# A change to a kernel

A Trainium2 kernel in raw Bass. Each change is traced through the code before it is run; then its result is given, and at the end why.

## The inputs

The reference program's inputs, by name, type and shape:

~~~text
x: float32 [8, 512, 256]
ctx_768: float32 [8, 512, 192]
g_xattn: float32 [1]
g_ffn: float32 [1]
L0_xattn_Wq: float32 [256, 256]
L0_xattn_bq: float32 [256]
L0_xattn_Wk: float32 [192, 256]
L0_xattn_bk: float32 [256]
L0_xattn_Wv: float32 [192, 256]
L0_xattn_bv: float32 [256]
L0_xattn_Wo: float32 [256, 256]
L0_xattn_bo: float32 [256]
L0_ffn_gate_weight: float32 [8, 256]
L0_ffn_w1: float32 [8, 1024, 256]
L0_ffn_b1: float32 [8, 1024]
L0_ffn_w2: float32 [8, 256, 1024]
L0_ffn_b2: float32 [8, 256]
~~~

## The kernel

This version passes the check below. Parts that the changes do not touch are left out, as marked.

~~~python
from contextlib import ExitStack
import concourse.bass as bass
from concourse import mybir
F32 = mybir.dt.float32
F32R = mybir.dt.float32r
I32 = mybir.dt.int32
ALU = mybir.AluOpType
ACT = mybir.ActivationFunctionType
AX_X = mybir.AxisListType.X
P = 128
BATCH, SEQ, DIM = 8, 512, 256
CTX = 192
TOKENS = BATCH * SEQ
HEADS, HDIM = 16, 16
CLAMP = 10000.0
EXPERTS, HIDDEN = 8, 1024
EPS = 1e-5
KEPT_FROM = 4 * 256 * 6 - 1
KT = DIM // P
TT = SEQ // P
GROUP = 4
GROUPS = HEADS // GROUP
VW = HDIM + 1
ROWS = 1 + 3 * HDIM
KEPT = 1 + 2 * HDIM
# ... lines 26 to 31 stand in the diff
    eng.wait_ge(sem, value)
class Names:
    def __init__(self, nc, ctx):
        self.nc, self.ctx = nc, ctx
    def sb(self, name, shape, dt=F32, side=None):
        return self.ctx.enter_context(self.nc.sbuf_tensor(name, shape, dt, side=side))
    def ps(self, name, shape):
        return self.ctx.enter_context(self.nc.psum_tensor(name, shape, F32))
    def sem(self, name):
        return self.ctx.enter_context(self.nc.semaphore(name))
def flat(tile):
    return tile[:].rearrange("p a b -> p (a b)")
# ... lines 44 to 68 stand in the diff
        ps_k = n.ps("ps_k", [P, KT, SEQ])
        ps_v = n.ps("ps_v", [P, TT, DIM])
        zeroed = n.sem("a_zeroed")
        const_rows_set = n.sem("a_const_rows_set")
        consts_moved = n.sem("a_consts_moved")
        fills_zeroed = n.sem("a_fills_zeroed")
# ... lines 75 to 81 stand in the diff
        bq_ready = n.sem("a_bq_ready")
        eps_set = n.sem("a_eps_set")
        stats_done = n.sem("a_stats_done")
# ... lines 85 to 88 left out
        xT_ready = n.sem("a_xT_ready")
        q_in_psum = n.sem("a_q_in_psum")
        k_in_psum = n.sem("a_k_in_psum")
        v_in_psum = n.sem("a_v_in_psum")
        q_full_ready = n.sem("a_q_full_ready")
        k_full_ready = n.sem("a_k_full_ready")
        hi_done = n.sem("a_hi_done")
# ... lines 96 to 105 stand in the diff
                pair(bb, False)
# ... lines 107 to 129 stand in the diff
                b = bb * 2 + p
                for name, tile, ready in (("k", k_hl[p], k_split), ("q", q_hl[p], q_split)):
                    sp.wait_ge(ready, b + 1)
                    rows = scratch[name][bass.ds(b, 1)].rearrange("a (k h r) t -> h r (a k) t", k=KT, r=KEPT)
                    for part in range(2):
                        for k in range(KT):
                            sp.dma_start(rows[:, 1 + part * HDIM:1 + (part + 1) * HDIM, k], tile[:, part, k].bitcast(F32)).then_inc(stored[p], 16)
            def store_v(bb, p):
                b = bb * 2 + p
# ... lines 139 to 147 stand in the diff
            with sp.Fori(0, BATCH // 2 - 1) as bb:
                for p in range(2):
                    load_x(bb + 1, p)
                    store_qk(bb, p)
                    load_ctx(bb + 1, p)
                    store_v(bb, p)
            sp.wait_ge(fills_zeroed, 1)
            sp.wait_ge(consts_moved, 48)
            sp.wait_ge(stored[0], STORES)
            for g in range(GROUPS - 1):
                load_qk(sp, scratch, keep, 0, g, first_loaded)
# ... lines 159 to 171 stand in the diff
            for p in range(2):
                pool.memset(ctx_t[p][rest:rest + 1, 1, :], 1.0).then_inc(ones_set, 1)
            pool.wait_ge(ones_set, 2)
            pool.memset(keep["ident"][:], 0.0).then_inc(ident_set, 1)
            pool.wait_ge(ident_set, 1)
# ... lines 177 to 195 stand in the diff
                wait(pe, xT_ready, b)
                for k in range(KT):
                    for t in range(TT):
                        mm = pe.transpose(ps_x[:, k, t * P:(t + 1) * P], xn[p][:, t, k * P:(k + 1) * P], keep["ident"][:])
# ... lines 200 to 226 stand in the diff
                    project(bb, p)
                    if not (last and p == 1):
# ... lines 229 to 241 stand in the diff
                act.wait_ge(stats_done, b * 4 + 4)
                act.activation(std[:], meanvar[:, 1, :], ACT.Sqrt, bias=eps[:, 0:1]).then_inc(std_done, 1)
            def take_x(bb, p):
# ... lines 245 to 251 stand in the diff
                wait(act, k_split, b)
                act.activation(k_full[:], ps_k[:], ACT.Copy).then_inc(k_full_ready, 1)
                act.wait_ge(q_in_psum, b + 1)
                wait(act, q_split, b)
# ... lines 256 to 261 stand in the diff
                    if more:
                        root(bb + p, 1 - p)
# ... lines 264 to 277 stand in the diff
                dve.tensor_tensor(hl[:, 1], full[:], hl[:, 0].bitcast(F32), ALU.subtract).then_inc(done, 1)
            def layer_norm(bb, p):
                b = bb * 2 + p
# ... lines 281 to 286 left out
                for t in range(TT):
                    ins = dve.tensor_scalar(xn[p][:, t, :], x_t[p][:, t, :], meanvar[:, 0, t:t + 1], rstd[:, t:t + 1],
                                            ALU.subtract, ALU.mult)
                ins.then_inc(xn_ready, 1)
            def take(bb, p):
                b = bb * 2 + p
                wait(dve, stored[p], bb * STORES)
                dve.wait_ge(k_full_ready, b + 1)
# ... lines 295 to 309 stand in the diff
                              ("k", keep["k_st"][g], ((0, 1 + HDIM), (1, KEPT)))):
        src = scratch[name][bass.ds(b, 1)].rearrange("a (g k h r) t -> (a g) h r k t", g=GROUPS, k=2, h=2)
        for half in range(2):
            row = half * 64 + 64 - ROWS
            for lo, hi in pieces:
                to = dst[row:row + hi - lo, :, :] if name == "q" else dst[row:row + hi - lo, half:GROUP:2, :]
                sp.dma_start(to.bitcast(F32), src[g, half, lo:hi]).then_inc(loaded, 16)
                row += hi - lo
def mean_variance(dve, tiles, stats, meanvar, done, b):
    size = tiles[0].shape[-1]
    for t, tile in enumerate(tiles):
# ... lines 321 to 324 left out
    dve.tensor_tensor(mean, stats[:, :, 1], stats[:, :, 4], ALU.add)
    dve.tensor_tensor(diff, stats[:, :, 1], stats[:, :, 4], ALU.subtract)
    dve.tensor_tensor(dev, stats[:, :, 2], stats[:, :, 5], ALU.add).then_inc(done, 1)
    dve.wait_ge(done, b * 4 + 2)
    dve.tensor_scalar(mean, mean, 0.5, None, ALU.mult)
    dve.tensor_scalar(dev, dev, 1.0 / size, None, ALU.mult)
    dve.scalar_tensor_tensor(out=diff, in0=diff, scalar=0.25, in1=diff, op0=ALU.mult, op1=ALU.mult).then_inc(done, 1)
    dve.wait_ge(done, b * 4 + 3)
    dve.tensor_tensor(var, dev, diff, ALU.add).then_inc(done, 1)
def reciprocal_root(dve, std, var, newton, done, b):
# ... lines 335 to 337 left out
    dve.tensor_tensor(square, first, first, ALU.mult).then_inc(done, 1)
    dve.wait_ge(done, b * 5 + 2)
    dve.scalar_tensor_tensor(out=scaled, in0=var, scalar=EPS, in1=square, op0=ALU.add, op1=ALU.mult).then_inc(done, 1)
    dve.wait_ge(done, b * 5 + 3)
    dve.tensor_scalar(square, scaled, -0.5, 1.5, ALU.mult, ALU.add).then_inc(done, 1)
    dve.wait_ge(done, b * 5 + 4)
    dve.tensor_tensor(result, first, square, ALU.mult).then_inc(done, 1)
# ... lines 345 to 376 left out
def build_attend(nc, io, scratch, keep):
    with ExitStack() as ctx:
        n_ = Names(nc, ctx)
        ident = keep["ident"]
        q_st, k_st, wo = keep["q_st"], keep["k_st"], keep["wo"]
        v_st = [n_.sb(f"v_st{i}", [P, TT, GROUP, VW]) for i in range(GROUPS)]
        bo_gated = n_.sb("bo_gated", [P, DIM])
        low = n_.sb("low", [P, 2, GROUP * TT])
        low_rows = n_.sb("low_rows", [GROUP * TT, P], F32R)
        probs_T = [keep["w_raw"][:].rearrange("p (j q) -> p j q", j=GROUP)]
# ... lines 387 to 389 left out
        attn = n_.sb("attn", [P, TT, DIM])
        attn_T = n_.sb("attn_T", [P, KT, SEQ])
        x_res = n_.sb("x_res", [P, TT, DIM])
        fits = n_.sb("fits", [P, 3, GROUP * TT])
        xn = n_.sb("xn_b", [P, TT, DIM])
        stats = n_.sb("stats_b", [P, TT, 6])
        moments = n_.sb("moments_b", [P, 10, TT])
        exponent, quarter, half, one = (n_.sb(name, [P, TT]) for name in ("exponent", "quarter", "half", "one"))
        gw_raw = n_.sb("gw_raw", [P, KT, EXPERTS])
        logits_T = n_.sb("logits_T", [P, SEQ])
# ... lines 400 to 405 stand in the diff
        ps_m = n_.ps("ps_m", [P, SEQ])
        consts_set = n_.sem("b_consts_set")
        bo_loaded = n_.sem("b_bo_loaded")
        bo_ready = n_.sem("b_bo_ready")
# ... lines 410 to 429 left out
        gw_loaded = n_.sem("b_gw_loaded")
        gw_hi_done = n_.sem("b_gw_hi_done")
        gw_ready = n_.sem("b_gw_ready")
        o_zeroed = n_.sem("b_o_zeroed")
# ... lines 434 to 449 left out
        def _(sp):
            def load_group(b, g):
# ... lines 452 to 457 left out
                sp.dma_start(v_st[g][:].rearrange("p t h w -> p t (h w)"),
                             src[:, :, g * GROUP * VW:(g + 1) * GROUP * VW]).then_inc(v_loaded[g], 16)
# ... lines 460 to 465 left out
            def batch(b):
# ... lines 467 to 473 left out
                if exists(b):
                    wait(sp, in_psum["x2T"], b * KT)
                    wait(sp, xn_ready, b * 2)
                    sp.dma_start(x_res[:], io["x"][bass.ds(b * SEQ, SEQ), :].rearrange("(t p) d -> p t d", p=P)).then_inc(x_loaded, 16)
            for g in range(GROUPS - 1):
                sp.sem_inc(qk_loaded[g], 128)
            sp.dma_start(gw_raw[:], io["gwT"].rearrange("(k p) e -> p k e", p=P)).then_inc(gw_loaded, 16)
            load_group(0, 0)
            sp.dma_start(bo_gated[:], io["bo"].rearrange("(a n) -> a n", a=1).to_broadcast([P, DIM])).then_inc(bo_loaded, 16)
# ... lines 483 to 488 stand in the diff
        @block.gpsimd
        def _(pool):
            pool.memset(fits[:], 0.0).then_inc(consts_set, 1)
            pool.memset(gw[:].bitcast(F32), 0.0).then_inc(consts_set, 1)
# ... lines 493 to 499 stand in the diff
                first = b * 9
                pool.wait_ge(stats_done, b * 2 + 2)
                wait(pool, xn_ready, b * 2)
                pool.tensor_tensor(diff, stats[:, :, 1], stats[:, :, 4], ALU.subtract)
                pool.tensor_tensor(dev, stats[:, :, 2], stats[:, :, 5], ALU.add)
                pool.tensor_tensor(root, stats[:, :, 1], stats[:, :, 4], ALU.add).then_inc(moment_done, 1)
                pool.wait_ge(moment_done, first + 1)
                pool.tensor_tensor(square, diff, diff, ALU.mult)
                pool.tensor_scalar(spread, dev, 1.0 / DIM, EPS, ALU.mult, ALU.add)
                pool.tensor_scalar(mean, root, 0.5, 0.0, ALU.mult, ALU.add).then_inc(moment_done, 1)
                pool.wait_ge(moment_done, first + 2)
                pool.tensor_tensor(diff, square, quarter[:], ALU.mult).then_inc(moment_done, 1)
                pool.wait_ge(moment_done, first + 3)
                pool.tensor_tensor(var, spread, diff, ALU.add).then_inc(moment_done, 1)
# ... lines 514 to 516 left out
                pool.tensor_tensor(root_2, root, root, ALU.mult).then_inc(moment_done, 1)
                pool.wait_ge(moment_done, first + 6)
                pool.tensor_tensor(scaled, root_2, var, ALU.mult).then_inc(moment_done, 1)
                pool.wait_ge(moment_done, first + 7)
                pool.tensor_tensor(root_2, one[:], scaled, ALU.subtract)
                pool.tensor_tensor(spread, root, half[:], ALU.mult).then_inc(moment_done, 1)
                pool.wait_ge(moment_done, first + 8)
                pool.tensor_tensor(dev, root_2, spread, ALU.mult).then_inc(moment_done, 1)
                pool.wait_ge(moment_done, first + 9)
                pool.tensor_tensor(rstd, root, dev, ALU.add).then_inc(rstd_done, 1)
            with pool.Fori(0, BATCH) as b:
                pool.wait_ge(x_loaded, b * 16 + 16)
                pool.tensor_tensor(x_res[:], x_res[:], bo_gated[:].rearrange("p (a d) -> p a d", a=1)
                                   .to_broadcast([P, TT, DIM]), ALU.add).then_inc(x_biased, 1)
                reciprocal_root(b)
        @block.tensor
        def _(pe):
# ... lines 534 to 591 left out
            def gate_logits(b, i):
                pe.wait_ge(taken["xnT"], b * KT + KT)
                parts = [(x, k) for k in range(KT) for x in (x_hi, x_lo)]
# ... lines 595 to 612 left out
            def batch(b):
                for g in range(GROUPS):
                    ahead = group_after(b, g, 2)
                    for k in range(TT):
# ... lines 617 to 631 left out
                            scores(*ahead, k, 2)
                        if exists(b):
                            scores_T(b, g, k, 3)
# ... lines 635 to 663 stand in the diff
                    wait(dve, in_psum["low"], group_no(b, g) - 1)
                    wait(dve, lows_checked, group_no(b, g) - 1)
                dve.wait_ge(scores_in_psum, 2 * n + u + 1)
                at = (j % 2) * 2 * TT + (j // 2) * TT + 2 * u
                dve.tensor_reduce(low[:, g % 2, at:at + 2], ps_s[u][:], AX_X, ALU.min).then_inc(low_done, 1)
            def check_lows(b, g):
                dve.wait_ge(low_done, group_no(b, g) * 2 * GROUP + 2 * GROUP)
                wait(dve, lows_checked, group_no(b, g))
                dve.scalar_tensor_tensor(out=fits[:, 0, :], in0=low[:, g % 2, :], scalar=FITS, in1=fits[:, 0, :],
                                         op0=ALU.is_le, op1=ALU.add)
                dve.scalar_tensor_tensor(out=fits[:, 1, :], in0=low[:, g % 2, :], scalar=-FITS, in1=fits[:, 1, :],
                                         op0=ALU.is_ge, op1=ALU.add).then_inc(lows_checked, 1)
            def normalise(b, i):
# ... lines 677 to 682 left out
                dve.reciprocal(recip[:], heads[:, :, :, HDIM]).then_inc(recip_done, 1)
# ... lines 684 to 687 left out
                dve.tensor_tensor(attn[:, :, i * GROUP * HDIM:(i + 1) * GROUP * HDIM].rearrange("p t (j d) -> p t j d", j=GROUP),
                                  heads[:, :, :, 0:HDIM],
                                  recip[:].rearrange("p t (j a) -> p t j a", a=1).to_broadcast([P, TT, GROUP, HDIM]),
                                  ALU.mult).then_inc(taken["out"], 1)
            def add_residual(b, i):
# ... lines 693 to 695 left out
                part = x_res[:, 2 * i:2 * i + 2, :]
                dve.scalar_tensor_tensor(out=part, in0=ps_m[:].rearrange("p (t d) -> p t d", t=2),
                                         scalar=keep["tanh_g"][:, 0:1], in1=part,
                                         op0=ALU.mult, op1=ALU.add).then_inc(taken["y"], 1)
# ... lines 700 to 714 left out
            def split(b, i):
# ... lines 716 to 718 left out
                dve.tensor_tensor(x_lo[:, i, at], ps_m[:], x_hi[:, i, at].bitcast(F32), ALU.subtract).then_inc(taken["xnT"], 1)
            def keep_logits(b, i):
                dve.wait_ge(in_psum["pick"], b + 1)
                dve.tensor_scalar(logits[:, :, bass.ds(b * TT, TT)], ps_m[:, 0:TT * EXPERTS].rearrange("p (t e) -> p e t", t=TT),
                                  1.0, None, ALU.mult).then_inc(taken["pick"], 1)
# ... lines 724 to 756 left out
            dve.tensor_reduce(fits_sum[:], fits[:].rearrange("p a n -> p (a n)"), AX_X, ALU.add).then_inc(fits_summed, 1)
# ... lines 758 to 760 left out
        def _(act):
            def exps(b, g, k, heads):
# ... lines 763 to 765 left out
                for j in heads:
                    act.wait_ge(t_in_psum, n * GROUP + j + 1)
                    act.activation(probs_T[k][:, j, :], ps_t[j % 2][:], ACT.Exp, scale=-1.0).then_inc(exp_done, 1)
            def copy_out(b, g):
                act.wait_ge(pv_done, quad_no(b, g, TT - 1) + 1)
                wait(act, in_psum["out"], group_no(b, g))
                act.activation(o_sb[:], ps_o[:], ACT.Copy).then_inc(o_copied, 1)
            def take_lows(b, i):
# ... lines 774 to 776 left out
                act.activation(low_rows[:], ps_m[0:GROUP * TT, 0:P], ACT.Copy, scale=-1.0).then_inc(taken["low"], 1)
            def take_rows(b, i):
                act.wait_ge(in_psum["rows"], b * KT + i + 1)
                wait(act, in_psum["y"], b * 2)
                act.activation(attn_T[:, i, :], ps_m[:], ACT.Copy).then_inc(taken["rows"], 1)
            def take_x2(b, i):
                if isinstance(b, int):
                    act.wait_ge(in_psum["x2T"], b * KT + i + 1)
                act.activation(out_T[:, i, bass.ds(b * SEQ, SEQ)], ps_m[:], ACT.Copy).then_inc(taken["x2T"], 1)
            def take_hi(b, i):
                if isinstance(b, int):
                    act.wait_ge(in_psum["xnT"], b * KT + i + 1)
                act.activation(x_hi[:, i, bass.ds(b * SEQ, SEQ)], ps_m[:], ACT.Copy).then_inc(hi_done, 1)
            def take_logits(b, i):
                act.wait_ge(in_psum["logits"], b + 1)
                wait(act, in_psum["pick"], b)
                act.activation(logits_T[:], ps_m[:], ACT.Copy).then_inc(taken["logits"], 1)
# ... lines 794 to 842 left out
        self.before = b * (PER_BATCH // 2) + at // 2
        self.order = b * PER_BATCH + at
def build_attend_clipped(nc, io, scratch, keep):
    with ExitStack() as ctx:
        n_ = Names(nc, ctx)
# ... lines 848 to 851 left out
        wo = n_.sb("g_wo", [P, GROUPS, DIM])
# ... lines 853 to 864 left out
        zeroed = n_.sem("g_zeroed")
# ... lines 866 to 883 left out
        def _(sp):
            clip = sp.value_load(keep["clip_flag"][0:1, 0:1], min_val=0, max_val=1)
            with sp.If(clip > 0):
                sp.wait_ge(zeroed, 5)
                for j in range(GROUP):
                    sp.dma_start(wo[32 * j:32 * j + HDIM, :, :],
                                 io["Wo"].rearrange("(g h d) n -> h d g n", g=GROUPS, h=GROUP)[j]).then_inc(wo_loaded, 16)
                sp.dma_start(wo[HDIM:HDIM + 1, 0, :], io["bo"].rearrange("(a n) -> a n", a=1)).then_inc(wo_loaded, 16)
# ... lines 892 to 926 left out
        def _(pool):
# ... lines 928 to 934 left out
        def _(pe):
# ... lines 936 to 1020 left out
        def _(dve):
            clip = dve.value_load(keep["clip_flag"][0:1, 0:1], min_val=0, max_val=1)
            with dve.If(clip > 0):
# ... lines 1024 to 1048 left out
                def add_residual(b, units):
                    dve.wait_ge(x_loaded, b * 16 + 16)
                    for i, u in enumerate(units):
                        dve.wait_ge(unit_in_psum, u.order + 1)
                        part = x_res[:, 2 * i:2 * i + 2, :]
# ... lines 1054 to 1078 left out
        def _(act):
# ... lines 1080 to 1123 left out
LEAD = 2
# ... lines 1125 to 1131 left out
def build_experts(nc, io, scratch, keep):
    with ExitStack() as ctx:
        n = Names(nc, ctx)
        ident = keep["ident"]
        x_hi, x_lo, out_T, gw, pick, logits = (keep[name] for name in ("x_hi", "x_lo", "out_T", "gw", "pick", "logits"))
        w_raw, raw_loaded = keep["w_raw"][:], keep["raw_loaded"]
# ... lines 1138 to 1146 left out
        gate = [n.sb(f"gate{i}", [P, SEQ]) for i in range(2)]
# ... lines 1148 to 1154 left out
        zero = n.sb("zero_c", [P, 1])
# ... lines 1156 to 1177 left out
        consts_set = n.sem("c_consts_set")
# ... lines 1179 to 1204 left out
        w_hi_done = n.sem("d_w_hi_done")
# ... lines 1206 to 1230 left out
        def _(sp):
# ... lines 1232 to 1290 left out
        def _(pool):
# ... lines 1292 to 1298 left out
            def split(e, p, half, skip=0):
# ... lines 1300 to 1303 left out
                raw = first_w2 if half == 1 and isinstance(e, int) and e == 0 else w_raw
                hi, lo, raw = weight_views(p, half, raw, slice(skip, HT))
# ... lines 1306 to 1317 left out
        def _(pe):
# ... lines 1319 to 1351 left out
            def first(e, p, c, j):
                pe.wait_ge(gelu_done, tile_no(e, c, j) + 1)
                at = slice(j * P, (j + 1) * P)
                parts = [(w, x, k) for k in range(KT)
# ... lines 1356 to 1439 left out
        def _(act):
            act.wait_ge(consts_set, 6)
            act.sem_inc(gelu_done, RING)
            clip = act.value_load(keep["clip_flag"][0:1, 0:1], min_val=0, max_val=1)
            with act.If(clip > 0):
                with act.Fori(0, BATCH) as b:
# ... lines 1446 to 1449 left out
                    act.activation(logits_T[:], ps_l[:, 0, :], ACT.Copy).then_inc(logits_T_ready, 1)
                    act.activation(out_T[:, :, bass.ds(b * SEQ, SEQ)], ps_x2, ACT.Copy).then_inc(x2T_kept, 1)
# ... lines 1452 to 1462 left out
            for c in range(SEARCH + 1):
                for j in range(HT):
# ... lines 1465 to 1467 left out
                    if c == SEARCH and j == LEAD:
                        act.wait_ge(gates_in_psum, 1)
                        act.activation(gates_T[:].rearrange("p h t -> p (h t)"), ps_h[:, 0, 0:2 * P], ACT.Copy).then_inc(gates_T_ready, 1)
# ... lines 1471 to 1473 left out
            def expert(e, p, loads):
                act.wait_ge(bias_loaded[p], loads * 32)
# ... lines 1476 to 1483 left out
        def _(dve):
            dve.wait_ge(consts_set, 6)
            clip = dve.value_load(keep["clip_flag"][0:1, 0:1], min_val=0, max_val=1)
            with dve.If(clip > 0):
# ... lines 1488 to 1499 left out
                def split(b):
                    at = bass.ds(b * SEQ, SEQ)
                    dve.wait_ge(turned, b + 1)
                    dve.tensor_scalar(x_hi[:, :, at], ps_xn, 1.0, None, ALU.mult).then_inc(hi_done, 1)
                    dve.wait_ge(hi_done, b + 1)
                    dve.tensor_tensor(x_lo[:, :, at], ps_xn, x_hi[:, :, at].bitcast(F32), ALU.subtract).then_inc(lo_done, 1)
                def keep_logits(b):
                    dve.wait_ge(picked, b + 1)
                    dve.tensor_scalar(logits[:, :, bass.ds(b * TT, TT)],
                                      ps_l[:, 1, 0:TT * EXPERTS].rearrange("p (t e) -> p e t", t=TT),
                                      1.0, None, ALU.mult).then_inc(logits_kept, 1)
# ... lines 1511 to 1522 left out
            def split_lead(half, raw):
                hi, lo, raw = weight_views(0, half, raw, slice(0, LEAD))
                dve.wait_ge(raw_loaded[half], 16)
                dve.tensor_copy(hi, raw).then_inc(lead_hi_done, 1)
                dve.wait_ge(lead_hi_done, half + 1)
                dve.tensor_tensor(lo, raw, hi.bitcast(F32), ALU.subtract).then_inc(lead_ready, 1)
# ... lines 1529 to 1536 left out
            def split_lo(at, j):
                dve.wait_ge(h_hi_done, at + 1)
                dve.tensor_tensor(h_lo[:, j % RING, :], gelu[:, j % GELUS, :], h_hi[:, j % RING, :].bitcast(F32),
                                  ALU.subtract).then_inc(h_ready, 1)
# ... lines 1541 to 1544 left out
            dve.tensor_scalar(below[:], logits[:], 0.0, None, ALU.is_lt, ALU.add, accum_out=count[:]).then_inc(counted, 1)
# ... lines 1546 to 1552 left out
            dve.tensor_scalar(sign[:], negative[:], -2.0, 1.0, ALU.mult, ALU.add).then_inc(sign_set, 1)
            dve.tensor_scalar(rank[:], negative[:], float(total - 1 - 2 * KEPT_FROM), float(KEPT_FROM),
                              ALU.mult, ALU.add).then_inc(sign_set, 1)
            split_lo(LEAD, LEAD)
            dve.wait_ge(sign_set, 2)
            dve.tensor_scalar(signed[:], logits[:], sign[:, 0:1], None, ALU.mult).then_inc(candidate_set, 1)
            def search_round(i, slot):
# ... lines 1560 to 1566 left out
                dve.tensor_scalar(change[:], ps_h[:, slot, 0:1], rank[:, 0:1], bit[:, 0:1], ALU.is_gt, ALU.mult).then_inc(sums_read, 1)
# ... lines 1568 to 1578 left out
            dve.tensor_tensor(kth[:], candidate[:].bitcast(F32), sign[:], ALU.mult).then_inc(gate_step, 1)
            dve.wait_ge(gate_step, 1)
            dve.scalar_tensor_tensor(out=below[:], in0=logits[:], scalar=kth[:, 0:1], in1=logits[:],
                                     op0=ALU.is_ge, op1=ALU.mult).then_inc(gate_step, 1)
            dve.wait_ge(gate_step, 2)
            dve.tensor_scalar(signed[:], below[:], keep["tanh_g"][:, 1:2], None, ALU.mult).then_inc(gates_ready, 1)
            def add_chunk(e, p, c, s, order=None):
# ... lines 1586 to 1594 left out
                part = out_T[:, :, bass.ds(c * SEQ, SEQ)]
                dve.tensor_tensor(part, part, gated[:], ALU.add).then_inc(added, 1)
            def add_early(c, order):
# ... lines 1598 to 1604 left out
                part = out_T[:, :, c * SEQ:(c + 1) * SEQ]
                dve.tensor_tensor(part, part, early[c][:], ALU.add).then_inc(added, 1)
# ... lines 1607 to 1631 left out
            expert(EXPERTS - 1, 1)
            add_chunk(EXPERTS - 1, 1, BATCH - 1, 1)
def build(nc, io):
    with ExitStack() as ctx:
        n = Names(nc, ctx)
        keep = {"ident": n.sb("ident", [P, P]), "tanh_g": n.sb("tanh_g", [P, 2]), "clip_flag": n.sb("clip_flag", [P, 1], I32)}
        def scratch_of(name, shape):
            return nc.dram_tensor(name, shape, F32).ap()
        scratch = {
            "q": scratch_of("q_scratch", (BATCH, HEADS * KEPT, SEQ)),
            "k": scratch_of("k_scratch", (BATCH, HEADS * KEPT, SEQ)),
            "v": scratch_of("v_scratch", (BATCH, P, TT * HEADS * VW)),
            "x2": scratch_of("x2_scratch", (TOKENS, DIM)),
            "gates": scratch_of("gates_scratch", (EXPERTS * BATCH, SEQ)),
        }
        keep["w_raw"] = n.sb("w_raw", [P, KT * HIDDEN], F32, "right")
        keep["raw_loaded"] = [n.sem(f"w{i}_raw_loaded") for i in (1, 2)]
        assert GROUP * SEQ == KT * HIDDEN == HT * DIM
        with ExitStack() as loads_ctx:
            loads = Names(nc, loads_ctx)
# ... lines 1652 to 1657 stand in the diff
            keep["out_T"] = n.sb("out_T_acc", [P, KT, TOKENS])
            keep["gw"] = n.sb("gw", [P, KT, P], F32R)
            keep["pick"] = n.sb("pick", [P, EXPERTS])
            keep["logits"] = n.sb("logits", [P, EXPERTS, TILES])
            build_attend(nc, io, scratch, keep)
        build_attend_clipped(nc, io, scratch, keep)
        scratch["x2"] = scratch["x2"].rearrange("(b s) d -> b (s d)", b=BATCH)
        build_experts(nc, io, scratch, keep)
def kernel(**inputs):
# ... lines 1667 to 1670 left out
    attn = {w: a[f"L0_xattn_{w}"] for w in ("Wq", "bq", "Wk", "bk", "Wv", "bv", "Wo", "bo")}
    arrays = {
        "x": a["x"].reshape(TOKENS, DIM),
        "ctxT": a["ctx_768"].transpose(0, 2, 1),
        "g_xattn": a["g_xattn"],
        "g_ffn": a["g_ffn"],
        **attn,
        "bq": attn["bq"].reshape(KT, P).T,
# ... lines 1679 to 1685 left out
    io, feeds = {}, {}
    for name, array in arrays.items():
        feeds[f"in_{name}"] = np.ascontiguousarray(array)
        io[name] = nc.dram_tensor(f"in_{name}", array.shape, mybir.dt.from_np(array.dtype), kind="ExternalInput").ap()
    io["out_T"] = nc.dram_tensor("out_T", (DIM, TOKENS), F32, kind="ExternalOutput").ap()
# ... lines 1691 to 1693 left out
~~~

## The check

Each version is built for the chip and then run in the instruction-level simulator with its race detector on. The run must end, and the outputs must be finite and agree with the reference within bounds. A version can fail by a data race, a semaphore race, a deadlock, NaN or inf, wrong values, a read of memory that it has not written, or a refusal by the build. The simulator fills memory that was never written with NaN and refuses most reads of bytes that still belong to an earlier tile.

## Change 1, to the kernel above

~~~diff
--- before.py
+++ after.py
@@ -26,6 +26,7 @@
 FITS = CLAMP - 104.0
 SUM_LEAST = 0.01
 HT = HIDDEN // P
+STORES = 16 * (2 * 2 * KT + 1)
 def wait(eng, sem, value):
     if isinstance(value, int) and value <= 0:
         return
@@ -44,25 +45,26 @@
 def build_project(nc, io, scratch, keep):
     with ExitStack() as ctx:
         n = Names(nc, ctx)
-        wq = n.sb("wq", [P, KT, DIM])
-        wk = n.sb("wk", [P, KT, DIM])
-        wv = n.sb("wv", [P, KT, DIM])
+        q_hl, k_hl = ([n.sb(f"{name}_hl{i}", [P, 2, KT, SEQ], F32R) for i in range(2)] for name in ("q", "k"))
+        v_out = [n.sb(f"v_out{i}", [P, TT, HEADS, VW]) for i in range(2)]
+        w_raw, w_hi, w_lo = ({w: n.sb(f"{w}_{part}", [P, KT, DIM], dt) for w in ("wk", "wq", "wv")}
+                             for part, dt in (("raw", F32), ("hi", F32R), ("lo", F32R)))
+        zero = n.sb("zero_a", [P, 1])
         bq = n.sb("bq_col", [P, KT])
         bq_scaled = n.sb("bq_scaled", [P, KT])
         gates_in = n.sb("gates_in", [P, 2])
         eps = n.sb("eps_a", [P, 1])
         x_t = [n.sb(f"x_t{i}", [P, TT, DIM]) for i in range(2)]
         ctx_t = [n.sb(f"ctx_t{i}", [P, KT, SEQ]) for i in range(2)]
+        ctx_hi, ctx_lo = ([n.sb(f"ctx_{part}{i}", [P, KT, SEQ], F32R) for i in range(2)] for part in ("hi", "lo"))
         stats = n.sb("stats_a", [P, TT, 6])
         meanvar = n.sb("meanvar_a", [P, 4, TT])
         std = n.sb("std_a", [P, TT])
         newton = n.sb("newton_a", [P, 4, TT])
         xn = [n.sb(f"xn_a{i}", [P, TT, DIM]) for i in range(2)]
-        xn_T = n.sb("xn_T", [P, KT, SEQ])
+        xn_hi, xn_lo = (n.sb(f"xn_{part}", [P, KT, SEQ], F32R) for part in ("hi", "lo"))
         q_full = n.sb("q_full", [P, KT, SEQ])
         k_full = n.sb("k_full", [P, KT, SEQ])
-        q_hl, k_hl = ([n.sb(f"{name}_hl{i}", [P, 2, KT, SEQ], F32R) for i in range(2)] for name in ("q", "k"))
-        v_out = [n.sb(f"v_out{i}", [P, TT, HEADS, VW]) for i in range(2)]
         const_rows = n.sb("const_rows", [P, 2, SEQ])
         ps_x = n.ps("ps_x", [P, KT, SEQ])
         ps_q = n.ps("ps_q", [P, KT, SEQ])
@@ -75,7 +77,12 @@
         first_loaded = n.sem("a_first_loaded")
         ones_set = n.sem("a_ones_set")
         ident_set = n.sem("a_ident_set")
-        w_loaded = n.sem("a_w_loaded")
+        w_loaded = {w: n.sem(f"a_{w}_loaded") for w in w_raw}
+        w_hi_done = n.sem("a_w_hi_done")
+        w_split = n.sem("a_w_split")
+        ctx_hi_done = n.sem("a_ctx_hi_done")
+        ctx_split = n.sem("a_ctx_split")
+        xn_hi_done = n.sem("a_xn_hi_done")
         small_loaded = n.sem("a_small_loaded")
         x_loaded = [n.sem(f"a_x_loaded{i}") for i in range(2)]
         ctx_loaded = [n.sem(f"a_ctx_loaded{i}") for i in range(2)]
@@ -96,10 +103,9 @@
         q_split = n.sem("a_q_split")
         k_split = n.sem("a_k_split")
         v_ready = n.sem("a_v_ready")
-        stored = [n.sem(f"a_stored{i}") for i in range(2)]
+        stored = keep["stored"]
         block = ctx.enter_context(nc.Block())
         rest = CTX - P
-        STORES = 16 * (2 * 2 * KT + 1)
         def pairs(eng, pair):
             pair(0, False)
             with eng.Fori(1, BATCH // 2 - 1) as bb:
@@ -107,23 +113,13 @@
             pair(BATCH // 2 - 1, True)
         @block.sync
         def _(sp):
-            sp.dma_start(gates_in[:, 0:1], io["g_xattn"].rearrange("(a b) -> a b", a=1).to_broadcast([P, 1])).then_inc(small_loaded, 16)
-            sp.dma_start(gates_in[:, 1:2], io["g_ffn"].rearrange("(a b) -> a b", a=1).to_broadcast([P, 1])).then_inc(small_loaded, 16)
-            sp.dma_start(bq[:], io["bq"]).then_inc(small_loaded, 16)
-            sp.dma_start(wq[:], io["Wq"].rearrange("(k p) n -> p k n", p=P)).then_inc(w_loaded, 16)
-            sp.dma_start(keep["wo"][:], io["Wo"].rearrange("(k p) n -> p k n", p=P)).then_inc(consts_moved, 16)
-            sp.wait_ge(zeroed, 2)
-            for w, w_in, b_in in ((wk, "Wk", "bk"), (wv, "Wv", "bv")):
-                sp.dma_start(w[:, 0, :], io[w_in][0:P, :]).then_inc(w_loaded, 16)
-                sp.dma_start(w[0:rest, 1, :], io[w_in][P:CTX, :]).then_inc(w_loaded, 16)
-                sp.dma_start(w[rest:rest + 1, 1, :], io[b_in].rearrange("(a n) -> a n", a=1)).then_inc(w_loaded, 16)
             def load_x(bb, p):
                 b = bb * 2 + p
                 wait(sp, xn_ready, b - 1)
                 sp.dma_start(x_t[p][:], io["x"][bass.ds(b * SEQ, SEQ), :].rearrange("(t p) d -> p t d", p=P)).then_inc(x_loaded[p], 16)
             def load_ctx(bb, p):
                 b = bb * 2 + p
-                wait(sp, v_in_psum, b - 1)
+                wait(sp, ctx_split, b - 1)
                 sp.dma_start(ctx_t[p][:, 0, :], io["ctxT"][bass.ds(b, 1), 0:P, :].rearrange("a c t -> (a c) t")).then_inc(ctx_loaded[p], 16)
                 sp.dma_start(ctx_t[p][0:rest, 1, :], io["ctxT"][bass.ds(b, 1), P:CTX, :].rearrange("a c t -> (a c) t")).then_inc(ctx_loaded[p], 16)
             def store_qk(bb, p):
@@ -139,9 +135,22 @@
                 sp.wait_ge(v_ready, b + 1)
                 sp.dma_start(scratch["v"][bass.ds(b, 1), :, :].rearrange("a p n -> p (a n)"),
                              v_out[p][:].rearrange("p t h w -> p (t h w)")).then_inc(stored[p], 16)
-            for p in range(2):
-                load_x(0, p)
-                load_ctx(0, p)
+            def load_with_bias(w, w_in, b_in):
+                sp.dma_start(w_raw[w][:, 0, :], io[w_in][0:P, :]).then_inc(w_loaded[w], 16)
+                sp.dma_start(w_raw[w][0:rest, 1, :], io[w_in][P:CTX, :]).then_inc(w_loaded[w], 16)
+                sp.dma_start(w_raw[w][rest:rest + 1, 1, :], io[b_in].rearrange("(a n) -> a n", a=1)).then_inc(w_loaded[w], 16)
+            load_x(0, 0)
+            sp.wait_ge(zeroed, 2)
+            load_with_bias("wk", "Wk", "bk")
+            load_ctx(0, 0)
+            sp.dma_start(w_raw["wq"][:], io["Wq"].rearrange("(k p) n -> p k n", p=P)).then_inc(w_loaded["wq"], 16)
+            for i, gate in enumerate(("g_xattn", "g_ffn")):
+                sp.dma_start(gates_in[:, i:i + 1], io[gate].rearrange("(a b) -> a b", a=1).to_broadcast([P, 1])).then_inc(small_loaded, 16)
+            sp.dma_start(bq[:], io["bq"]).then_inc(small_loaded, 16)
+            load_with_bias("wv", "Wv", "bv")
+            load_x(0, 1)
+            load_ctx(0, 1)
+            sp.dma_start(keep["wo"][:], io["Wo"].rearrange("(k p) n -> p k n", p=P)).then_inc(consts_moved, 16)
             sp.wait_ge(const_rows_set, 2)
             for i, name in enumerate(("q", "k")):
                 sp.dma_start(scratch[name].rearrange("b (h r) t -> (b h) r t", r=KEPT)[:, 0, :], const_rows[:, i, :]).then_inc(consts_moved, 16)
@@ -159,13 +168,11 @@
             for p in range(2):
                 store_qk(BATCH // 2 - 1, p)
                 store_v(BATCH // 2 - 1, p)
-            for p in range(2):
-                sp.wait_ge(stored[p], STORES * BATCH // 2)
             sp.wait_ge(first_loaded, 128 * (GROUPS - 1))
         @block.gpsimd
         def _(pool):
-            pool.memset(wk[rest:P, 1, :], 0.0).then_inc(zeroed, 1)
-            pool.memset(wv[rest:P, 1, :], 0.0).then_inc(zeroed, 1)
+            for w in ("wk", "wv"):
+                pool.memset(w_raw[w][rest:P, 1, :], 0.0).then_inc(zeroed, 1)
             for p in range(2):
                 pool.memset(ctx_t[p][rest:P, 1, :], 0.0).then_inc(zeroed, 1)
             pool.wait_ge(zeroed, 4)
@@ -177,19 +184,46 @@
             pool.affine_select(out=keep["ident"][:], in_=keep["ident"][:], compare_op=ALU.not_equal, fill=1.0,
                                base=0, pattern=[[-1, P]], channel_multiplier=1).then_inc(ident_set, 1)
             pool.wait_ge(ident_set, 2)
+            pool.memset(zero[:], 0.0).then_inc(ones_set, 1)
+            pool.wait_ge(ones_set, 3)
+            def split_weights(i, w, loads):
+                pool.wait_ge(w_loaded[w], loads * 16)
+                pool.tensor_tensor(w_hi[w][:], w_raw[w][:], zero[:].rearrange("p (a b) -> p a b", a=1).to_broadcast([P, KT, DIM]),
+                                   ALU.add).then_inc(w_hi_done, 1)
+                pool.wait_ge(w_hi_done, i + 1)
+                pool.tensor_tensor(w_lo[w][:], w_raw[w][:], w_hi[w][:].bitcast(F32), ALU.subtract).then_inc(w_split, 1)
+            def split_ctx(bb, p):
+                b = bb * 2 + p
+                pool.wait_ge(ctx_loaded[p], bb * 32 + 32)
+                wait(pool, v_in_psum, b - 1)
+                pool.tensor_tensor(ctx_hi[p][:], ctx_t[p][:], zero[:].rearrange("p (a b) -> p a b", a=1).to_broadcast([P, KT, SEQ]),
+                                   ALU.add).then_inc(ctx_hi_done, 1)
+                pool.wait_ge(ctx_hi_done, b + 1)
+                pool.tensor_tensor(ctx_lo[p][:], ctx_t[p][:], ctx_hi[p][:].bitcast(F32), ALU.subtract).then_inc(ctx_split, 1)
+            split_weights(0, "wk", 3)
+            split_ctx(0, 0)
+            split_weights(1, "wq", 1)
+            split_weights(2, "wv", 3)
             for p in range(2):
                 pool.memset(v_out[p][:], 1.0).then_inc(ones_set, 1)
+            split_ctx(0, 1)
             for i in range(2):
                 pool.memset(const_rows[:, i, :], float(i)).then_inc(const_rows_set, 1)
             for s in range(GROUPS):
                 pool.memset(keep["q_st"][s][:].bitcast(F32), 0.0)
                 ins = pool.memset(keep["k_st"][s][:].bitcast(F32), 0.0)
             ins.then_inc(fills_zeroed, 1)
+            with pool.Fori(1, BATCH // 2) as bb:
+                for p in range(2):
+                    split_ctx(bb, p)
         @block.tensor
         def _(pe):
             pe.wait_ge(ident_set, 2)
-            pe.wait_ge(ones_set, 2)
-            pe.wait_ge(w_loaded, 16 * 7)
+            def product(out, w, x):
+                parts = [(a, b, k) for k in range(KT) for a, b in ((0, 0), (0, 1), (1, 0))]
+                for i, (a, b, k) in enumerate(parts):
+                    mm = pe.matmul(out, w(a, k), x(b, k), start=(i == 0), stop=(i == len(parts) - 1))
+                return mm
             def turn(bb, p):
                 b = bb * 2 + p
                 pe.wait_ge(xn_ready, b + 1)
@@ -200,27 +234,24 @@
                 mm.then_inc(xT_in_psum, 1)
             def project(bb, p):
                 b = bb * 2 + p
-                pe.wait_ge(ctx_loaded[p], bb * 32 + 32)
+                pe.wait_ge(ctx_split, b + 1)
                 wait(pe, k_full_ready, b)
+                wk, wq = ((w_hi[w], w_lo[w]) for w in ("wk", "wq"))
+                ctx_parts, xn_parts = (ctx_hi[p], ctx_lo[p]), (xn_hi, xn_lo)
                 for m in range(KT):
-                    for k in range(KT):
-                        mm = pe.matmul(ps_k[:, m, :], wk[:, k, m * P:(m + 1) * P], ctx_t[p][:, k, :],
-                                       start=(k == 0), stop=(k == KT - 1))
+                    mm = product(ps_k[:, m, :], lambda a, k: wk[a][:, k, m * P:(m + 1) * P], lambda a, k: ctx_parts[a][:, k, :])
                 mm.then_inc(k_in_psum, 1)
                 pe.wait_ge(xT_ready, b + 1)
                 wait(pe, q_full_ready, b * 2)
                 for m in range(KT):
-                    for k in range(KT):
-                        mm = pe.matmul(ps_q[:, m, :], wq[:, k, m * P:(m + 1) * P], xn_T[:, k, :],
-                                       start=(k == 0), stop=(k == KT - 1))
+                    mm = product(ps_q[:, m, :], lambda a, k: wq[a][:, k, m * P:(m + 1) * P], lambda a, k: xn_parts[a][:, k, :])
                 mm.then_inc(q_in_psum, 1)
             def values(bb, p):
                 b = bb * 2 + p
                 wait(pe, v_ready, b)
+                ctx_parts, wv = (ctx_hi[p], ctx_lo[p]), (w_hi["wv"], w_lo["wv"])
                 for t in range(TT):
-                    for k in range(KT):
-                        mm = pe.matmul(ps_v[:, t, :], ctx_t[p][:, k, t * P:(t + 1) * P], wv[:, k, :],
-                                       start=(k == 0), stop=(k == KT - 1))
+                    mm = product(ps_v[:, t, :], lambda a, k: ctx_parts[a][:, k, t * P:(t + 1) * P], lambda a, k: wv[a][:, k, :])
                 mm.then_inc(v_in_psum, 1)
             def pair(bb, last):
                 for p in range(2):
@@ -229,13 +260,10 @@
                         turn(bb + p, 1 - p)
                     values(bb, p)
             turn(0, 0)
+            pe.wait_ge(w_split, 3)
             pairs(pe, pair)
         @block.scalar
         def _(act):
-            act.wait_ge(small_loaded, 48)
-            act.activation(keep["tanh_g"][:], gates_in[:], ACT.Tanh)
-            act.activation(bq_scaled[:], bq[:], ACT.Copy, scale=-(HDIM ** -0.5)).then_inc(bq_ready, 1)
-            act.wait_ge(bq_ready, 1)
             act.wait_ge(eps_set, 1)
             def root(bb, p):
                 b = bb * 2 + p
@@ -245,7 +273,7 @@
                 b = bb * 2 + p
                 act.wait_ge(xT_in_psum, b + 1)
                 wait(act, q_in_psum, b)
-                act.activation(xn_T[:], ps_x[:], ACT.Copy).then_inc(xT_ready, 1)
+                act.activation(xn_hi[:], ps_x[:], ACT.Copy).then_inc(xn_hi_done, 1)
             def take_qk(bb, p):
                 b = bb * 2 + p
                 act.wait_ge(k_in_psum, b + 1)
@@ -256,6 +284,12 @@
                 for m in range(KT):
                     act.activation(q_full[:, m, :], ps_q[:, m, :], ACT.Identity, bias=bq_scaled[:, m:m + 1],
                                    scale=-(HDIM ** -0.5)).then_inc(q_full_ready, 1)
+            def take_v(bb, p):
+                b = bb * 2 + p
+                wait(act, stored[p], bb * STORES)
+                act.wait_ge(v_in_psum, b + 1)
+                act.activation(v_out[p][:, :, :, 0:HDIM], ps_v[:].rearrange("p t (h d) -> p t h d", h=HEADS),
+                               ACT.Copy).then_inc(v_ready, 1)
             def pair(bb, last):
                 for p in range(2):
                     more = not (last and p == 1)
@@ -264,14 +298,19 @@
                     take_qk(bb, p)
                     if more:
                         take_x(bb + p, 1 - p)
+                    take_v(bb, p)
             root(0, 0)
+            act.wait_ge(small_loaded, 48)
+            act.activation(bq_scaled[:], bq[:], ACT.Copy, scale=-(HDIM ** -0.5)).then_inc(bq_ready, 1)
             take_x(0, 0)
+            act.activation(keep["tanh_g"][:], gates_in[:], ACT.Tanh)
+            act.wait_ge(bq_ready, 1)
+            act.wait_ge(ones_set, 5)
             pairs(act, pair)
         @block.vector
         def _(dve):
             dve.memset(eps[:], EPS).then_inc(eps_set, 1)
             dve.wait_ge(eps_set, 1)
-            dve.wait_ge(ones_set, 4)
             def split(full, hl, done, count):
                 dve.tensor_copy(hl[:, 0], full[:]).then_inc(hi_done, 1)
                 dve.wait_ge(hi_done, count)
@@ -295,15 +334,18 @@
                 split(k_full, k_hl[p], k_split, b * 2 + 1)
                 dve.wait_ge(q_full_ready, b * 2 + 2)
                 split(q_full, q_hl[p], q_split, b * 2 + 2)
-                dve.wait_ge(v_in_psum, b + 1)
-                dve.tensor_copy(v_out[p][:, :, :, 0:HDIM],
-                                ps_v[:].rearrange("p t (h d) -> p t h d", h=HEADS)).then_inc(v_ready, 1)
+            def split_x(bb, p):
+                dve.wait_ge(xn_hi_done, bb * 2 + p + 1)
+                dve.tensor_tensor(xn_lo[:], ps_x[:], xn_hi[:].bitcast(F32), ALU.subtract).then_inc(xT_ready, 1)
             def pair(bb, last):
                 for p in range(2):
                     if not (last and p == 1):
                         layer_norm(bb + p, 1 - p)
                     take(bb, p)
+                    if not (last and p == 1):
+                        split_x(bb + p, 1 - p)
             layer_norm(0, 0)
+            split_x(0, 0)
             pairs(dve, pair)
 def load_qk(sp, scratch, keep, b, g, loaded):
     for name, dst, pieces in (("q", keep["q_st"][g], ((0, KEPT), (1, 1 + HDIM))),
@@ -400,6 +442,7 @@
         x_hi, x_lo, out_T, gw, pick, logits = (keep[name] for name in ("x_hi", "x_lo", "out_T", "gw", "pick", "logits"))
         fits_sum = n_.sb("fits_sum", [P, 1])
         ones = n_.sb("ones_b", [P, P])
+        zero = n_.sb("zero_b", [P, 1])
         ps_s = [n_.ps(f"ps_s{i}", [P, 2, SEQ]) for i in range(2)]
         ps_t = [n_.ps(f"ps_t{i}", [P, SEQ]) for i in range(2)]
         ps_o = n_.ps("ps_o", [P, SEQ])
@@ -483,6 +526,8 @@
             for g in (1, 2):
                 load_group(0, g)
             send_lows(0, 0)
+            for p in range(2):
+                sp.wait_ge(keep["stored"][p], STORES * BATCH // 2)
             batches(sp, batch)
             sp.wait_ge(pv_done, quad_no(BATCH - 1, GROUPS - 1, 0) + 1)
             load_weights(sp, io, keep["w_raw"][:], 0, 0).then_inc(keep["raw_loaded"][0], 16)
@@ -493,7 +538,17 @@
             pool.memset(ones[:], 1.0).then_inc(consts_set, 1)
             for tile, value in ((exponent, -0.5), (quarter, 0.25), (half, 0.5), (one, 1.0)):
                 pool.memset(tile[:], value).then_inc(consts_set, 1)
-            pool.wait_ge(consts_set, 7)
+            pool.memset(zero[:], 0.0).then_inc(consts_set, 1)
+            pool.wait_ge(consts_set, 8)
+            pool.tensor_tensor(pick[:], ident[:, 0:EXPERTS], ident[:, EXPERTS:2 * EXPERTS], ALU.add).then_inc(gw_ready, 1)
+            pool.wait_ge(gw_loaded, 16)
+            pool.tensor_tensor(gw[:, :, 0:EXPERTS], gw_raw[:], zero[:].rearrange("p (a b) -> p a b", a=1).to_broadcast([P, KT, EXPERTS]),
+                               ALU.add).then_inc(gw_hi_done, 1)
+            pool.wait_ge(gw_hi_done, 1)
+            pool.tensor_tensor(gw[:, :, EXPERTS:2 * EXPERTS], gw_raw[:], gw[:, :, 0:EXPERTS].bitcast(F32),
+                               ALU.subtract).then_inc(gw_ready, 1)
+            pool.wait_ge(bo_loaded, 16)
+            pool.tensor_tensor(bo_gated[:], bo_gated[:], keep["tanh_g"][:, 0:1].to_broadcast([P, DIM]), ALU.mult).then_inc(bo_ready, 1)
             pool.wait_ge(bo_ready, 1)
             def reciprocal_root(b):
                 mean, dev, diff, square, spread, var, root, root_2, scaled, rstd = (moments[:, i, :] for i in range(10))
@@ -635,29 +690,21 @@
                         if more:
                             scores(*ahead, k, 3)
                         shared(b, SHARED.get((g, k, 1)))
-            pe.wait_ge(o_zeroed, 1)
-            pe.wait_ge(gw_ready, 2)
             for g in range(2):
                 for j in range(GROUP):
                     for t in range(TT):
                         scores(0, g, j, t)
                 if g == 0:
                     turn_lows(0, 0).then_inc(in_psum["low"], 1)
+            pe.wait_ge(o_zeroed, 1)
+            pe.wait_ge(gw_ready, 2)
             batches(pe, batch)
             pe.wait_ge(fits_summed, 1)
             pe.matmul(ps_m[:, 0:1], ones[:], fits_sum[:], start=True, stop=True).then_inc(fits_in_psum, 1)
         @block.vector
         def _(dve):
             dve.memset(ps_o[:], 0.0).then_inc(o_zeroed, 1)
-            dve.wait_ge(consts_set, 7)
-            dve.tensor_tensor(pick[:], ident[:, 0:EXPERTS], ident[:, EXPERTS:2 * EXPERTS], ALU.add).then_inc(gw_ready, 1)
-            dve.wait_ge(gw_loaded, 16)
-            dve.tensor_copy(gw[:, :, 0:EXPERTS], gw_raw[:]).then_inc(gw_hi_done, 1)
-            dve.wait_ge(gw_hi_done, 1)
-            dve.tensor_tensor(gw[:, :, EXPERTS:2 * EXPERTS], gw_raw[:], gw[:, :, 0:EXPERTS].bitcast(F32),
-                              ALU.subtract).then_inc(gw_ready, 1)
-            dve.wait_ge(bo_loaded, 16)
-            dve.tensor_scalar(bo_gated[:], bo_gated[:], keep["tanh_g"][:, 0:1], None, ALU.mult).then_inc(bo_ready, 1)
+            dve.wait_ge(consts_set, 8)
             def lows(b, g, j, u):
                 n = head_no(b, g, j)
                 if j == 0 and u == 0:
@@ -1652,6 +1699,7 @@
             keep["q_st"] = [loads.sb(f"q_st{i}", [P, GROUP // 2, SEQ], F32R, "right") for i in range(GROUPS)]
             keep["k_st"] = [loads.sb(f"k_st{i}", [P, GROUP, SEQ], F32R, "right") for i in range(GROUPS)]
             keep["wo"] = loads.sb("wo", [P, KT, DIM], F32, "right")
+            keep["stored"] = [loads.sem(f"a_stored{i}") for i in range(2)]
             build_project(nc, io, scratch, keep)
             for name in ("x_hi", "x_lo"):
                 keep[name] = n.sb(name, [P, KT, TOKENS], F32R)
~~~

### Trace

1. Hunks in order.
- `STORES` becomes module level, 16 * (2*2*2 + 1) = 144.
- Project allocation: `q_hl`, `k_hl`, `v_out` come first; `w_raw/w_hi/w_lo` dicts, `zero`, `ctx_hi/lo`, `xn_hi/xn_lo` are added.
- Semaphores: `w_loaded` per weight, `w_hi_done`, `w_split`, `ctx_hi_done`, `ctx_split`, `xn_hi_done`; `stored` comes from `keep`.
- SP: loads reordered, `load_ctx` waits on `ctx_split`, the final `stored` waits leave.
- Pool: weight and context splits. PE: three F32R products per k. ACT: `take_x` writes `xn_hi`, new `take_v`. DVE: `split_x`, no copy of V.
- Attend: `zero_b`; SP `stored` waits before `batches`; Pool takes over pick, gw and bo_gated; PE waits move; DVE waits for 8.
- build: `keep["stored"]` from `loads`.

2. Space in project. `q_hl`+`k_hl` 32768, `v_out` 8704, nine weight tiles of 2048 = 18432, `x_t` 8192, `ctx_t` 8192, `ctx_hi/lo` 16384, `xn` 8192, `xn_hi/lo` 8192, full tiles 8192, `const_rows` 4096: 121344, with the small tiles under 123000. The right side holds `w_raw` 8192, `q_st` 16384, `k_st` 32768, `wo` 2048 = 59392. About 182 KB of about 208 KiB fits. PSUM is four tensors of 4 KiB, unchanged. Attend grows by one [P,1] tile, 4 bytes; its other tiles are partly unprinted, so no exact total can be formed, and the growth is small.

3. Weight loads. Pool increments `zeroed` for wk, wv, ctx0, ctx1; SP waits for 2 and then writes row 64 of chunk 1, so the bias lands after the zero. `load_with_bias` posts 3*16 = 48; `split_weights(0,"wk",3)` waits for 48, wq for 16, wv for 48. The full increment is awaited, as the Trainium skill on DMA requires. Rows 65 to 127 of chunk 1 are zero, so every byte read was written.

4. Pool reading its own output. Its cores are not ordered by program order, per the Trainium skill's GPSIMD page. `zero` is followed by `pool.wait_ge(ones_set, 3)`: two ones rows plus zero. `w_hi` has `w_hi_done >= i + 1` before the subtract; `ctx_hi` has `ctx_hi_done >= b + 1`. All operands are in SBUF, so the PSUM ban is not touched. The shape [P,1,1] broadcasts to [P,KT,DIM]. The ones row of `ctx_t` was awaited with `ones_set >= 2`.

5. Can `ctx_t` be overwritten early? `load_ctx` for b=2 waits `ctx_split >= 1`, the increment of the lo subtract of batch 0, last reader of `ctx_t[0]`. b=3 waits for 2, b=7 for 6, which is batch 5 with p=1. Each closes. `split_ctx(b)` overwrites `ctx_hi[p]` after `v_in_psum >= b-1`: b=2 needs 1, values(0) finished; matmuls complete in order, so the K products of batch 0 are finished too.

6. PE. `product` with KT=2 issues six matmuls, start at i=0 and stop at i=5, both operands F32R. In `values` the first argument is the context (stationary) and the second is wv: correct for `ctx.T @ wv`. Two t groups share a bank, but they run one after the other, so a clearing start harms no open sum. The lambdas are called inside the same m or t. The omitted lo*lo term is of second order. `pe.wait_ge(w_split, 3)` precedes all products, and `ctx_split >= b+1` covers the ones row whose direct wait went.

7. `ps_x` now has two readers. ACT writes `xn_hi` after `xT_in_psum >= b+1` and `q_in_psum >= b`; DVE reads after `xn_hi_done >= b+1`, so the bank accesses are apart. The next transpose waits on `xT_ready >= b`, now incremented by DVE's subtract. `xn_lo` is overwritten only behind the same `q_in_psum` wait, through `xn_hi_done`. PE's `xT_ready >= b+1` covers both parts.

8. `take_v`. `v_out` memsets bring `ones_set` to 5 and ACT waits for 5 before `pairs`. For bb=1, p=0 it waits `stored[0] >= 144`, all nine stores of batch 0. Could a batch 2 store help meet it? SP issues k stores of batch 2 only after `k_split >= 3`, which DVE posts after its own wait for 144. No. `values` waits `v_ready >= b`, so `ps_v` is safe.

9. Deadlock in the first trips. SP start: only `zeroed >= 2`, then all first loads, then `const_rows_set >= 2`, which Pool reaches after waits on loads already issued. ACT: root(0), `small_loaded >= 48` (three DMAs), take_x(0). DVE: layer_norm(0), split_x(0) needs `xn_hi_done` 1, given by take_x(0). PE: turn(0), w_split. Pair p=0: DVE LN(1) needs ACT root(1), which is ahead of take_qk(0). PE project(0), turn(1), values(0); ACT take_qk(0), take_x(1), take_v(0); DVE take(0), split_x(1). PE project(1) waits `xT_ready` 2, given. SP store_v(0) gets `v_ready` 1 and goes on to load_x(3).

10. A middle trip and the last. b=4: Pool waits `ctx_loaded[0] >= 96` and `v_in_psum >= 3`; SP issues load_ctx(4) in trip bb=1 after store_qk(2); no cycle. b=7: `more` is false on ACT and the matching DVE guard skips both layer_norm and split_x; take_x runs 1 + 7 = 8 times, split_x 8, turn 8.

11. The removed tail wait: stores of the last batches may be in flight when project's tiles are freed. `q_hl`, `k_hl` now occupy the 32768 bytes that `x_hi` takes, and `v_out` lies in the start of `x_lo`. Attend's other tiles begin after `out_T`, above 98 KB, where no in-flight DMA reads. The early `load_group(0, g)` writes `v_st`, outside the range. Printed writers of `x_hi`/`x_lo` are `take_hi` and `split`, whose data derive from `x_res`; its DMA is issued in `batch`, after `sp.wait_ge(keep["stored"][p], STORES * BATCH // 2)` = 576 = 4*144. That orders the overwrite.

12. DRAM side: before that wait only batch 0 is loaded, covered by project's `stored[0] >= STORES`. Batches 6 and 7 are other rows. `send_lows(0,0)` ahead of the wait needs scores, lows and `take_lows`. The semaphores live in `loads_ctx`, which encloses `build_attend`.

13. Attend on Pool. Memsets: fits, gw, ones, four values, zero = 8, matching both waits of 8. `gw_ready` gets pick 1 and lo 1 = 2; PE waits for 2 before `batches`. `gw_hi_done` separates hi and lo. `bo_gated` is multiplied after `bo_loaded` and before `bo_ready` 1. PE's prologue uses neither `ps_o` nor gw. `bo` is issued by SP before the wait on lows, so Pool does not block it. Moving `tanh_g` on ACT leaves it in the earlier block, after `small_loaded`. Whether an unprinted line waits on these semaphores cannot be seen.

14. Weighing. No fault was found. The riskiest access is the overwrite of in-flight `q_hl`/`v_out` bytes by `x_hi`/`x_lo`, closed by the SP wait for 576 ahead of the `x_res` load. Remaining risk lies in unprinted attend lines and how the simulator treats a DMA that outlives its block. The forecast is a pass.

Verdict before the run: it passes the check (chance of passing: 82 in 100).

### Result

The version passed the check.

## Why change 1 passed

A near version failed with a data race:

~~~text
RaceCondition: Single-core race (core 0)
WRITE(gw) without proper synchronization with prior op READ(k_hl0) that updates a_stored0 to 480, but this WRITE only waited on a_stored0 >= 432. The prior op is SDMA packets on HWDGE queue of SP (qSPDynamicHW) engines 0,1,2,3,4,5,6,7 (#117 on engine 0).
Prior Instruction I-230 :  SP DMACopy out=[dt.float32@k_scratch_set+1630720:[[16896, 8], [512, 16], [1, 512]]] in=[dt.float32@k_hl0_set+1024:[[2048, 128], [1, 1], [1, 512]]] queue=qSPDynamicHW mode=Copy oob_is_err=True cce_op=AluOpType.bypass single_packet=False ant_dge_precooked=False  update:S[a_stored0]+=16
[cut]
~~~

From that version to this one:

~~~diff
--- before.py
+++ after.py
@@ -46,4 +46,6 @@
     with ExitStack() as ctx:
         n = Names(nc, ctx)
+        q_hl, k_hl = ([n.sb(f"{name}_hl{i}", [P, 2, KT, SEQ], F32R) for i in range(2)] for name in ("q", "k"))
+        v_out = [n.sb(f"v_out{i}", [P, TT, HEADS, VW]) for i in range(2)]
         w_raw, w_hi, w_lo = ({w: n.sb(f"{w}_{part}", [P, KT, DIM], dt) for w in ("wk", "wq", "wv")}
                              for part, dt in (("raw", F32), ("hi", F32R), ("lo", F32R)))
@@ -64,6 +66,4 @@
         q_full = n.sb("q_full", [P, KT, SEQ])
         k_full = n.sb("k_full", [P, KT, SEQ])
-        q_hl, k_hl = ([n.sb(f"{name}_hl{i}", [P, 2, KT, SEQ], F32R) for i in range(2)] for name in ("q", "k"))
-        v_out = [n.sb(f"v_out{i}", [P, TT, HEADS, VW]) for i in range(2)]
         const_rows = n.sb("const_rows", [P, 2, SEQ])
         ps_x = n.ps("ps_x", [P, KT, SEQ])
~~~

The change moves the wait for the last stores from the end of project into attend, so SP DMAs may still be reading `q_hl`, `k_hl` and `v_out` while attend reuses their bytes. Placement keeps this safe. The four hi/lo tiles take 4 × 8192 = 32768 bytes, the size of `x_hi`, and `v_out` (8704) falls inside `x_lo`. The printed writers of those two depend on `x_res`, loaded after `sp.wait_ge(keep["stored"][p], STORES * BATCH // 2)`, which waits for 576.

The near version allocated them after 75776 bytes of other tiles plus small ones. `k_hl0` then began past 92160, and its block at element 1024 (byte 4096) ended just past 98304, where `gw` starts after three tiles of 32768. The message names that block: a `k_hl0` read for batch 6 that brings `a_stored0` to 480 (432 + 3 × 16), while the `gw` write had only 432 behind it. The writer's instruction is cut. It is likely `pool.memset(gw[:].bitcast(F32), 0.0)`, which waits for no store.

The deciding rule comes from the message: a write over a DMA's source must be ordered after that DMA's read. The Trainium skill's DMA page adds that completion is known only from the full increment.

The trace in hindsight. The forecast was right. Step 11 decided it: it placed the in-flight sources under `x_hi` and `x_lo` and followed the wait for 576 to the `x_res` load. Its numbers recount: 32768, 8704, 98304 bytes and 4 × 144. Step 11 takes the writers of `x_hi` and `x_lo` from printed lines only, and step 13 assumes that PE's prologue leaves `ps_o` and `gw` alone; both lean on left-out lines. The pass settles, for the simulator, step 14's doubts about unprinted attend lines and about a DMA that outlives its block. The chip was not run.

To carry over. When the wait for outgoing DMAs is moved past the point where their source tiles are freed, lay out by byte offset which later tiles reuse those sources, and check that each first writer comes after the moved wait; a mere reordering of allocations can decide this.
